# A change to a kernel

A Trainium2 kernel in raw Bass. Each change is traced through the code before it is run; then its result is given, and at the end why.

## The inputs

From the reference program:

~~~python
kernel_name = 'mk_sandwich_d1_jaxref_r4_190b6e'
_drawn_inputs = setup_inputs
def setup_inputs(seed: int=0):
    np.random.seed(seed)
    _w = jnp.asarray
    def _L0_attn_setup():
        import jax, jax.numpy as jnp
        import numpy as np
        H = 16
        def rotate_half(x):
            x1 = x[..., ::2]
            x2 = x[..., 1::2]
            return jnp.concatenate((-x2, x1), axis=-1)
        def rope_cache(n, hd):
            freqs = 10000.0 ** (-jnp.arange(0, hd, 2, dtype=jnp.float32) / hd)
            angles = jnp.arange(n, dtype=jnp.float32)[:, None] * freqs
            sin = jnp.sin(angles)
            cos = jnp.cos(angles)
            sin = jnp.stack([sin, sin], axis=-1).reshape(n, hd)
            cos = jnp.stack([cos, cos], axis=-1).reshape(n, hd)
            return (sin, cos)
        key = jax.random.key(seed)
        k1, k2, k3 = jax.random.split(key, 3)
        dim, inner = (256, 256)
        x = jax.random.normal(k1, (2, 512, dim), dtype=jnp.float32)
        w_qkv = jax.random.normal(k2, (dim, 3 * inner), dtype=jnp.float32) * dim ** (-0.5)
        w_out = jax.random.normal(k3, (inner, dim), dtype=jnp.float32) * inner ** (-0.5)
        b_out = jnp.zeros((dim,), dtype=jnp.float32)
        return {'x': x, 'w_qkv': w_qkv, 'w_out': w_out, 'b_out': b_out}
    _L0_attn_in = _L0_attn_setup()
    def _L0_ffn_setup():
        import jax, jax.numpy as jnp
        import numpy as np
        TOP_K = 2
        key = jax.random.key(seed)
        ks = jax.random.split(key, 7)
        B, L, D, H, E, S = (2, 512, 256, 128, 16, 512)
        s = lambda fan_in: (1.0 / np.sqrt(fan_in)).astype(np.float32)
        return {'x': jax.random.normal(ks[0], (B, L, D), jnp.float32), 'gate_w': jax.random.normal(ks[1], (E, D), jnp.float32) * s(D), 'w1': jax.random.normal(ks[2], (E, H, D), jnp.float32) * s(D), 'w2': jax.random.normal(ks[3], (E, D, H), jnp.float32) * s(H), 'sfc1': jax.random.normal(ks[4], (S, D), jnp.float32) * s(D), 'sfc2': jax.random.normal(ks[5], (S, D), jnp.float32) * s(D), 'sfc3': jax.random.normal(ks[6], (D, S), jnp.float32) * s(S)}
    _L0_ffn_in = _L0_ffn_setup()
    _d = {'L0_attn_x': _L0_attn_in['x'], 'L0_attn_w_qkv': _L0_attn_in['w_qkv'], 'L0_attn_w_out': _L0_attn_in['w_out'], 'L0_attn_b_out': _L0_attn_in['b_out'], 'L0_ffn_gate_w': _L0_ffn_in['gate_w'], 'L0_ffn_w1': _L0_ffn_in['w1'], 'L0_ffn_w2': _L0_ffn_in['w2'], 'L0_ffn_sfc1': _L0_ffn_in['sfc1'], 'L0_ffn_sfc2': _L0_ffn_in['sfc2'], 'L0_ffn_sfc3': _L0_ffn_in['sfc3']}
    _x0 = _d['L0_attn_x']
    _d['L0_attn_x'] = jax.random.normal(jax.random.fold_in(jax.random.key(seed), 1), (8, 512, 256), dtype=_x0.dtype)
    del _x0
    return _d
def setup_inputs(seed=0):
    import zlib
    import numpy as np
    out = dict(_drawn_inputs(seed))
    spreads = {'L0_attn_b_out': (0.0, 0.1)}
    factors = {}
    for name, (base, spread) in spreads.items():
        noise = np.random.default_rng([zlib.crc32(name.encode()), seed]).standard_normal(out[name].shape)
        drawn = base * np.exp(spread * noise) if base else spread * noise
        out[name] = jnp.asarray(drawn.astype(out[name].dtype))
    for name, factor in factors.items():
        out[name] = (out[name] * factor).astype(out[name].dtype)
    return out
~~~

## The kernel

This version passes the check below. Parts that the changes do not touch are left out, as marked.

~~~python
import math
import concourse.bass as bass
from concourse import mybir
from contextlib import ExitStack
B, N, D, H, HD = 8, 512, 256, 16, 16
P = 128
QT = N // P
DC = D // P
GH = 4
ROW = D + 2
PADS = 2 * B * N
NT = B * QT
E, HID = 16, 128
S = 512
SC = S // P
# ... lines 16 to 22 left out
CHUNKS = ALL // N + 2
# ... lines 24 to 28 left out
U32 = mybir.dt.uint32
# ... lines 30 to 33 left out
def attention(nc, ctx, x_in, w_qkv, cos_in, sin_in, ident_in, turns, rows_in, split, later_weights, X, O_rows, ident, pad,
              banks, held_parts, qk, v_first, halves, norm_parts, ahead):
    def sb(name, shape, dt=F32):
        return ctx.enter_context(nc.sbuf_tensor(name, shape, dt))
    def sem(name):
        return ctx.enter_context(nc.semaphore(name))
    w_hi, w_lo, xt_hi, xt_lo = held_parts
    stats, meanvar, vareps, rstd = norm_parts
    cos = sb("cos", [P, QT, HD])
    sin = sb("sin", [P, QT, HD])
# ... lines 44 to 50 stand in the diff
    xn = scratch[:, :].rearrange("p (t d) -> p t d", d=D)
    rope_a, rope_b = scratch[:, 0:2 * D], scratch[:, 2 * D:4 * D]
    v_aug = [v_first, sb("v_aug1", [P, QT, H, 2 * HD])]
    turned_hi = [sb(f"turned_hi{k}", [P, N], F32R) for k in "qk"]
    turned_lo = [sb(f"turned_lo{k}", [P, N], F32R) for k in "qk"]
    q_st = [sb(f"q_st{i}", [P, 4, N], F32R) for i in range(3)]
    k_st = [sb(f"k_st{i}", [P, 4, N], F32R) for i in range(3)]
    probs_all = sb("probs", [P, 4, 2, N])
    probs = [[probs_all[:, 2 * k + p, :, :] for p in range(2)] for k in range(2)]
    w_raw = probs_all[:, 0:2, :, :].rearrange("p a b n -> p (a b n)")[:, 0:DC * 3 * D].rearrange("p (c n) -> p c n", c=DC)
    turned = turns[0:4 * N, :].rearrange("(j k c p a) d -> j k c p (a d)", j=2, k=2, c=2, a=2)
    negmax = [sb(f"negmax{i}", [P, QT, GH]) for i in range(2)]
    parts = sb("parts", [P, 2, 2, 2, QT])
    part_r = sb("part_r", [P, QT, GH], F32R)
    max_rows = sb("max_rows", [GH * 2 * QT, P], F32R)
    turned_av, o_blocks = sb("turned_av", [P, N]), sb("o_blocks", [P, N // 32, 32])
    rden = sb("rden", [P, N // 32])
    score, ring, av, misc = banks[0], banks[1:3], banks[3], banks[4]
    DOUBLE = NGT * 8 - 14
# ... lines 70 to 77 stand in the diff
        sem(x) for x in "var_done rstd_done xn_done xt_ps xth_done xtl_done".split())
    qk_ps, qk_out, v_ps, v_done, rope_part, rope_part_v, rope_sum, qk_done = (
        sem(x) for x in "qk_ps qk_out v_ps v_done rope_part rope_part_v rope_sum qk_done".split())
    turn_ps, high_done, low_done, nat_ps, max_done, nm_hi, nm_done = (
        sem(x) for x in "turn_ps high_done low_done nat_ps max_done nm_hi nm_done".split())
    mt_ps, mt_done, sc_ps, exp_done, av_ps, av_read, rden_done, on_done, o_done = (
        sem(x) for x in "mt_ps mt_done sc_ps exp_done av_ps av_read rden_done on_done o_done".split())
    chunk_high, chunk_low = (sem(x) for x in "chunk_high chunk_low".split())
    chunk_in, chunk_out = ([sem(f"{x}{i}") for i in range(2)] for x in ("chunk_in", "chunk_out"))
    stored, placed = ([sem(f"{x}{k}") for k in "qk"] for x in ("stored", "placed"))
    max_placed = [sem(f"max_placed{i}") for i in range(2)]
    x_v = x_in.rearrange("b (t p) d -> p (b t) d", p=P)
    w_v = w_qkv.rearrange("(c p) n -> p c n", p=P)
    FIRST_CHUNK = 2
    FILLED_AT = (4, 8, 12, 16)
    chunk_at = lambda G: G - FIRST_CHUNK if 0 <= G - FIRST_CHUNK < CHUNKS else None
    LEAD = 14
    ROUNDS = [(G, r) for G in range(-5, NGT) for r in range(8)]
    TAIL = [(NGT, r) for r in range(4)]
    def natural_at(G, r):
        n = G * 8 + r + LEAD
        return (n // 8, n // 4 % 2, n % 4) if 0 <= n < NGT * 8 else None
    def av_at(G, r):
        if r % 2:
            return None
        Ga, kt = (G, r // 2 - 1) if r else (G - 1, QT - 1)
        return (Ga, kt) if 0 <= Ga < NGT else None
    places = [misc[:, :], av[:, :], score[:, 0, :], score[:, 1, :], *(ring[i][:, a, :] for i in range(2) for a in range(2))]
    AHEAD_OF_ROUNDS = [
# ... lines 107 to 113 stand in the diff
    STEADY = {(0, 1): ("v", 4, 0), (0, 5): ("turn", 4, 0), (0, 7): ("turn", 4, 1), (1, 1): ("v", 3, 1), (1, 5): ("xt", 7, 0),
              (1, 7): ("xt", 7, 1), (2, 1): ("turn", 2, 2), (2, 5): ("turn", 2, 3), (2, 7): ("qk", 6, 0), (3, 1): ("qk", 5, 1),
              (3, 5): ("qk", 5, 2), (3, 7): ("qk", 5, 3)}
    def misc_at(G, r):
        if r == 3:
            return ("m", G + 1, 0) if 0 <= G + 1 < NGT else None
        if (G % NG, r) not in STEADY:
            return None
        what, ahead, n = STEADY[G % NG, r]
        b = (G + ahead) // NG
        if not 1 <= b < B or b == 1 and what in ("xt", "qk"):
# ... lines 125 to 128 left out
    def number(Gn, p, t):
        return Gn * 8 + p * 4 + t
    def rope_products(engine, t, raw, a, b, done):
        heads = lambda x: x.rearrange("p (h d) -> p h d", d=HD)
        src = heads(raw)
        c = cos[:, t, :].unsqueeze(1).broadcast_to([P, 2 * H, HD])
        engine.tensor_tensor(heads(a), src, c, ALU.mult).then_inc(done, 1)
        for half in range(2):
# ... lines 137 to 158 stand in the diff
        sp.dma_start(ident[:, :], ident_in).then_inc(tables, 16)
        sp.dma_start(cos[:, :, :], cos_in.rearrange("(t p) d -> p t d", p=P)).then_inc(tables, 16)
        sp.dma_start(sin[:, :, :], sin_in.rearrange("(t p) d -> p t d", p=P)).then_inc(tables, 16)
        sp.dma_start(X[:, QT:2 * QT, :], x_v[:, QT:2 * QT, :]).then_inc(x_second, 16)
        experts_t, w_out, gate_t, b_out = later_weights
        split_v = split.rearrange("c p a k r -> c k p a r")
        def load_chunk(c):
            if c > 1:
                sp.wait_ge(chunk_out[c % 2], 32 * (c // 2))
            if c < CHUNKS - 2:
                sp.dma_start(chunk[c % 2], experts_t[:, c * N:(c + 1) * N]).then_inc(chunk_in[c % 2], 16)
            elif c == CHUNKS - 2:
                heads = w_out.rearrange("(a g d) f -> g a d f", a=2, d=HD)
                for g in range(GH):
                    sp.dma_start(chunk[c % 2][32 * g:32 * g + 32, :], heads[g]).then_inc(chunk_in[c % 2], 16)
            else:
                sp.dma_start(chunk[c % 2][:, 0:D], gate_t).then_inc(chunk_in[c % 2], 16)
                sp.dma_start(chunk[c % 2][:, D:2 * D], b_out[None, :].broadcast_to([P, D])).then_inc(chunk_in[c % 2], 16)
        def store_chunk(c):
            sp.wait_ge(chunk_low, c + 1)
            for k, src in enumerate((chunk_hi[c % 2].bitcast(F32), chunk[c % 2])):
                sp.dma_start(split_v[c, k], src.rearrange("p (a r) -> p a r", r=P)).then_inc(chunk_out[c % 2], 16)
        def store(J, kind):
            for part, (src, done) in enumerate(((turned_hi, high_done), (turned_lo, low_done))):
                sp.wait_ge(done, J * 2 + kind + 1)
                sp.dma_start(turned[J % 2, kind, part], src[kind][:, :].bitcast(F32)).then_inc(stored[kind], 16)
        def place_maxima(G):
            sp.wait_ge(mt_done, G + 1)
# ... lines 187 to 208 stand in the diff
            later = 1 <= b < B
            if turn == 1 and later:
                store(2 * b, 1)
            if turn == 2 and later:
                store(2 * b + 1, 0)
            if 0 <= G + 1 < NGT:
                place_maxima(G + 1)
            if G == -1:
                for b in range(5, B):
                    sp.dma_start(X[:, b * QT:(b + 1) * QT, :], x_v[:, b * QT:(b + 1) * QT, :]).then_inc(x_rest, 16)
            if turn == 1 and later:
                place(sp, 2 * b, 1)
            if turn == 3 and later:
                place(sp, 2 * b + 1, 1)
# ... lines 223 to 228 left out
            if G in FILLED_AT:
                n = E // len(FILLED_AT)
                at = E * REGION + FILLED_AT.index(G) * n * P
                sp.dma_start(rows_in[at:at + n * P, :].rearrange("(s p) d -> p s d", p=P),
                             pad[:, :].unsqueeze(1).broadcast_to([P, n, ROW])).then_inc(filled, 16)
            if turn == 0 and later:
                place(sp, 2 * b, 0)
            if turn == 2 and later:
                store(2 * b + 1, 1)
                place(sp, 2 * b + 1, 0)
            if G == NGT - 4:
                for i in range(2):
                    sp.wait_ge(chunk_out[i], 32 * (CHUNKS // 2))
                sp.wait_ge(v_ps, 2 * B)
                sp.wait_ge(turn_ps, 4 * B)
                sp.wait_ge(av_ps, (B - 1) * NG * QT)
                ahead["sync"](sp)
        sp.wait_ge(filled, 16 * len(FILLED_AT))
# ... lines 247 to 259 stand in the diff
                pool.wait_ge(xn_done, b * QT)
            nc.gpsimd.tensor_tensor(rstd[:, :], vareps[:, :], halves[:, :], ALU.pow).then_inc(rstd_done, 1)
        def rotated(b, t):
            n = b * QT + t
            pool.wait_ge(qk_out, copied(b, t))
            if n > 0:
                pool.wait_ge(qk_done, n)
            if b > 1 and t == 0:
# ... lines 268 to 271 left out
        def rope_add(b, t, elsewhere=len(FIRST_BY_VECTOR)):
            n = b * QT + t
            pool.wait_ge(rope_part, (n - elsewhere) * 3 + 3)
            nc.gpsimd.tensor_tensor(qk[b % 2][:, t, :], rope_a, rope_b, ALU.add).then_inc(qk_done, 1)
        def max_split(Gn):
            of_pairs = lambda x: x[:, :, :].rearrange("p t (r a) -> p t r a", a=2)
            maxima = of_pairs(negmax[Gn % 2])
            part = lambda c: parts[:, :, c, :, :].rearrange("p a r t -> p t r a")
            pool.wait_ge(max_done, Gn * 8 + 8)
            if Gn > 0:
                pool.wait_ge(mt_ps, Gn)
            nc.gpsimd.tensor_copy(of_pairs(part_r), maxima).then_inc(nm_hi, 1)
            pool.wait_ge(nm_hi, Gn + 1)
            nc.gpsimd.tensor_copy(part(0), of_pairs(part_r).bitcast(F32)).then_inc(nm_done, 1)
            nc.gpsimd.tensor_tensor(part(1), maxima, of_pairs(part_r).bitcast(F32), ALU.subtract).then_inc(nm_done, 1)
        def chunk_rest(c):
# ... lines 288 to 294 stand in the diff
        for t in range(QT):
            if t == QT - 1:
                max_split(0)
            rotated(1, t)
            rope_add(1, t)
        for G in range(NGT):
            b = (G + 6) // NG
            if G % NG == 3 and b < B:
# ... lines 303 to 320 left out
    def scalar_engine(act):
        def a_job(b, what, n, bank=misc):
# ... lines 323 to 325 left out
                    act.wait_ge(v_ps, b * 2)
                nc.scalar.copy(xt_hi[:, n, :], bank[:, :]).then_inc(xth_done, 1)
            if what == "qk":
                act.wait_ge(qk_ps, b * QT + n + 1)
                if b * QT + n > 1:
                    act.wait_ge(qk_done, b * QT + n - 1)
                nc.scalar.copy(qk_raw[n % 2][:, :], bank[:, :]).then_inc(qk_out, 1)
            if what == "v":
# ... lines 334 to 339 stand in the diff
            act.wait_ge(turn_ps, J * 2 + kind + 1)
            if J > 0:
                act.wait_ge(stored[kind], 32 * J)
            nc.scalar.copy(turned_hi[kind][:, :], bank[:, :]).then_inc(high_done, 1)
        def misc_job(what, Gm, p):
            if what == "turn":
                turned_high(Gm, p)
            elif what == "m":
# ... lines 348 to 351 left out
            else:
                a_job(Gm, what, p)
        def operand_done():
            act.wait_ge(v_ps, 2 * B)
            act.wait_ge(o_done, 2 * DC)
        act.wait_ge(w_loaded, 16)
        nc.scalar.copy(w_hi[:, :, :], w_raw[:, :, :]).then_inc(w_hi_done, 1)
        act.wait_ge(ones_v, 1)
# ... lines 360 to 366 stand in the diff
        for G, r in ROUNDS:
            if G >= 0:
                R = G * 8 + r
                before = G * QT + r // 2 - 1
                if before > 0:
                    act.wait_ge(av_ps, before)
                for a in range(2):
                    act.wait_ge(sc_ps, R * 2 + a + 1)
                    nc.scalar.activation(probs[r // 2 % 2][r % 2][:, a, :], score_of(R)[:, a, :], ACT.Exp,
                                         scale=HD ** -0.5).then_inc(exp_done, 1)
            if misc_at(G, r):
                misc_job(*misc_at(G, r))
            if (G, r) == (-1, 3):
                what, b, n, place_of = AHEAD_OF_ROUNDS[-1]
                a_job(b, what, n, places[place_of])
            if r == 4 and chunk_at(G - 1) is not None:
                c = chunk_at(G - 1)
                act.wait_ge(chunk_in[c % 2], 16 * (c // 2 + 1 + (0, 3, 1)[max(c - CHUNKS + 3, 0)]))
                nc.scalar.copy(chunk_hi[c % 2], chunk[c % 2]).then_inc(chunk_high, 1)
            ahead["scalar"](act, G, r, operand_done)
    def vector_engine(dve):
# ... lines 388 to 397 left out
        def norm_apply(b, t):
            if t == 0:
                dve.wait_ge(rstd_done, b + 1)
                if b > 0:
                    dve.wait_ge(qk_done, b * QT)
                if b > 0:
                    dve.wait_ge(xt_ps, b * DC)
            nc.vector.tensor_scalar(xn[:, t, :], X[:, b * QT + t, :], meanvar[:, t, 0:1], rstd[:, t:t + 1],
                                    ALU.subtract, ALU.mult).then_inc(xn_done, 1)
# ... lines 407 to 410 left out
        def turned_low(J, kind, bank=misc):
            dve.wait_ge(high_done, J * 2 + kind + 1)
            nc.vector.tensor_tensor(turned_lo[kind][:, :], bank[:, :], turned_hi[kind][:, :].bitcast(F32),
                                    ALU.subtract).then_inc(low_done, 1)
        def row_max(Gn, p, t):
            dve.wait_ge(nat_ps, number(Gn, p, t) + 1)
            if t == 0 and p == 0 and Gn > 1:
                dve.wait_ge(nm_done, (Gn - 1) * 2)
            nc.vector.tensor_reduce(negmax[Gn % 2][:, t, 2 * p:2 * p + 2], ring[t % 2][:, :, :], AX.X, ALU.max,
                                    negate=True).then_inc(max_done, 1)
        def turn_values(Gn):
            dve.wait_ge(av_ps, Gn * QT + QT)
            if Gn > 0:
                dve.wait_ge(on_done, Gn)
            nc.vector.transpose(turned_av[:, :], av[:, :]).then_inc(av_read, 1)
            dve.wait_ge(av_read, Gn + 1)
            nc.vector.reciprocal(rden[:, :], turned_av[:, HD::2 * HD]).then_inc(rden_done, 1)
        def normalise(Gn):
            half = Gn % 2
            dve.wait_ge(rden_done, Gn + 1)
            if Gn > 1 and half == 0:
                dve.wait_ge(o_done, Gn // 2)
            nc.vector.tensor_tensor(
                o_blocks[:, :, half * HD:(half + 1) * HD],
                turned_av[:, :].rearrange("p (q j) -> p q j", j=2 * HD)[:, :, 0:HD],
                rden[:, :].unsqueeze(2).broadcast_to([P, N // 32, HD]), ALU.mult).then_inc(on_done, 1)
        def turn_back(Gn):
            b, c = Gn // NG, Gn % NG // 2
            dve.wait_ge(on_done, Gn + 1)
# ... lines 440 to 454 stand in the diff
        for t in range(QT):
            norm_stats(1, t)
        norm_aggregate(1)
        dve.wait_ge(tables, 48)
        for i, t in enumerate(FIRST_BY_VECTOR):
            dve.wait_ge(qk_ps, t + 1)
            if i > 1:
                dve.wait_ge(rope_sum, i - 1)
            pa, pb = (probs[1][i % 2][:, k, :] for k in range(2))
            rope_products(nc.vector, t, places[2 + t], pa, pb, rope_part_v)
            dve.wait_ge(rope_part_v, i * 3 + 3)
            nc.vector.tensor_tensor(qk[0][:, t, :], pa, pb, ALU.add).then_inc(rope_sum, 1)
# ... lines 467 to 469 left out
        for t in range(QT):
            norm_apply(1, t)
        for what, J, n, place_of in AHEAD_OF_ROUNDS[DC:]:
            if what == "xt":
                xt_low(J, n, places[place_of])
            if what == "turn":
                turned_low(J, n, places[place_of])
        for G, r in ROUNDS + TAIL:
# ... lines 478 to 490 left out
            if norm_at(G) == 2 and r == 0:
                dve.wait_ge(x_third, 16 * 3)
            if norm_at(G) == 5 and r == 0:
                dve.wait_ge(x_rest, 16 * (B - 5))
# ... lines 495 to 498 left out
            if norm_at(G) is not None and r == 7:
                for t in range(QT):
                    norm_apply(norm_at(G), t)
            ahead["vector"](dve, G, r)
    def tensor_engine(pe):
        def a_job(b, what, n, bank=misc):
# ... lines 505 to 511 left out
            if what == "qk":
                if n == 0:
                    pe.wait_ge(xtl_done, b * DC + DC)
                tiles, cols, width = [n], slice(0, 2 * D), 2 * D
            else:
                tiles, cols, width = [2 * n, 2 * n + 1], slice(2 * D, 3 * D), D
            terms = [(k, t, c, x, w) for k, t in enumerate(tiles) for c in range(DC)
                     for x, w in ((xt_lo, w_hi), (xt_hi, w_lo), (xt_hi, w_hi))]
            for j, (k, t, c, x, w) in enumerate(terms):
                last = nc.tensor.matmul(bank[:, k * width:(k + 1) * width], x[:, c, t * P:(t + 1) * P], w[:, c, cols],
                                        start=j == 0, stop=j == len(terms) - 1, skip_group_check=True)
            last.then_inc(qk_ps if what == "qk" else v_ps, 1)
        def misc_free(job):
            if job not in MISC_BEFORE:
                pe.wait_ge(qk_out, copied(1, 2))
                return
            what, Gm, n = MISC_BEFORE[job]
            if what == "turn":
                pe.wait_ge(low_done, Gm * 2 + n + 1)
            elif what == "m":
                pe.wait_ge(mt_done, Gm + 1)
            elif what == "xt":
                pe.wait_ge(xtl_done, Gm * DC + n + 1)
            elif what == "qk":
# ... lines 536 to 538 left out
        def turn_job(J, kind, bank=misc):
            b, half = J // 2, J % 2
            pe.wait_ge(qk_done, b * QT + QT)
            for t in range(QT):
                last = nc.tensor.transpose(bank[:, t * P:(t + 1) * P], qk[b % 2][:, t, (2 * kind + half) * P:(2 * kind + half + 1) * P],
                                           ident[:, :])
            last.then_inc(turn_ps, 1)
        def misc_job(job):
            what, Gm, p = job
            misc_free(job)
            if what == "turn":
                turn_job(Gm, p)
            elif what == "m":
                pe.wait_ge(nm_done, Gm * 2 + 2)
                nc.tensor.transpose(misc[0:GH * 2 * QT, 0:P], parts[:, :, :, :, :].rearrange("p a c r t -> p (a c r t)"),
                                    ident[:, :]).then_inc(mt_ps, 1)
            else:
                a_job(Gm, what, p)
# ... lines 557 to 563 stand in the diff
                pe.wait_ge(low_done, 4)
            q, k = operands(Gn, p)
            half = ring[t % 2]
            for a in range(2):
                rows = slice(64 * a, 64 * a + 48)
                last = nc.tensor.matmul(half[:, a, :], q[rows, t * P:(t + 1) * P], k[rows, :],
                                        start=True, stop=True)
            last.then_inc(nat_ps, 1)
        def scores(G, p, kt, a):
# ... lines 573 to 577 left out
            elif R > DOUBLE:
                pe.wait_ge(exp_done, R * 2 - 3 + a)
            elif R > 0:
                pe.wait_ge(exp_done, R * 2 - 1 + a)
            elif a == 0:
                pe.wait_ge(qk_out, copied(1, 1))
            q, k = operands(G, p)
            rows = slice(64 * a, 64 * a + 64)
            nc.tensor.matmul(score_of(R)[:, a, :], k[rows, kt * P:(kt + 1) * P], q[rows, :], start=True, stop=True).then_inc(sc_ps, 1)
        def attend(G, kt):
# ... lines 588 to 590 left out
                pe.wait_ge(v_done, b * 2 + 1)
                if G == 0:
                    pe.wait_ge(qk_out, copied(1, 3))
                if G > 0:
                    pe.wait_ge(av_read, G)
            if kt == QT // 2:
                pe.wait_ge(v_done, b * 2 + 2)
            for i in range(GH):
# ... lines 599 to 604 stand in the diff
        def job_ahead(what, b, n, place_of):
            if what == "qk" and b == 0 and n == 0:
                pe.wait_ge(w_split, 1)
            if what == "xt" and b == 1:
                pe.wait_ge(v_done, n + 1)
            if what == "turn":
# ... lines 611 to 618 stand in the diff
            if natural_at(G, r):
                natural_scores(*natural_at(G, r))
            if 0 <= G < NGT:
                scores(G, r % 2, r // 2, 1)
            if av_at(G, r):
# ... lines 624 to 631 stand in the diff
def run_block(nc, sync=None, gpsimd=None, scalar=None, vector=None, tensor=None):
    with nc.Block() as block:
        if sync:
            block.sync(sync)
        if gpsimd:
            block.gpsimd(gpsimd)
        if scalar:
            block.scalar(scalar)
# ... lines 640 to 643 left out
def products(nc, out_ap, pieces, first=True, last=True):
    n = 3 * len(pieces)
    terms = [pair for st, mv in pieces for pair in ((st[1], mv[0]), (st[0], mv[1]), (st[0], mv[0]))]
    for k, (a, b) in enumerate(terms):
# ... lines 648 to 653 left out
def feed_forward(nc, ctx, iota_in, upper_in, split, rows_in, rows_out, out, X, O_rows, ident, pad, before):
    def sb(name, shape, dt=F32):
        return ctx.enter_context(nc.sbuf_tensor(name, shape, dt))
    def sem(name):
        return ctx.enter_context(nc.semaphore(name))
# ... lines 659 to 662 left out
    turned_o = [sb(f"{x}1", [P, DC, N], F32R) for x in ("t_hi", "t_lo")]
# ... lines 664 to 668 left out
    base, power, result = (sb("row_" + x, [P, 2, QT]) for x in ("base", "power", "result"))
    with ExitStack() as for_attention:
        qk = [for_attention.enter_context(nc.sbuf_tensor(f"qk{i}", [P, QT, 2 * D], F32)) for i in range(2)]
        v_first = for_attention.enter_context(nc.sbuf_tensor("v_aug0", [P, QT, H, 2 * HD], F32))
    shared = sb("shared", [P, (ALL - S1) // P, 2, P], F32R)
    wide_bank = lambda name: ctx.enter_context(nc.psum_tensor(name, [P, 2, N], F32))
    banks = [wide_bank("scores"), wide_bank("ring0"), wide_bank("ring1")]
    banks += [ctx.enter_context(nc.psum_tensor(x, [P, N], F32)) for x in ("av", "misc")]
    pairs = projected[:, :, :, :].rearrange("p k c n -> p (k c n)")
    upper_r, ones_r, ident_r = (pairs[:, 4 * N + i * P:4 * N + (i + 1) * P] for i in range(3))
    small = pairs[:, 0:2 * N * 2].rearrange("p (a k r) -> p a k r", k=2, r=P)
# ... lines 680 to 682 left out
    split_v = split.rearrange("c p a k r -> p c a k r")
# ... lines 684 to 688 left out
    asem = lambda name: sem("a_" + name)
    tr_s, hi_s, lo_s, a_s, g_s, silu_s, h_s, hh_s, hl_s, y_s, kept_s = (
        sem("shared_" + x) for x in "tr hi lo a g silu h hh hl y kept".split())
    sums_s, ag_s, var_s, pow_s, nmr_s, z_s, held = (sem("norm_" + x) for x in "sums ag var pow nmr z held".split())
    ROWS = [0, 2, 4, 6, 7, 1, 3, 5]
    EARLY = 5
    small_in, shared_in, consts_in, consts, masks, set_s = (asem(x) for x in "small_in shared_in consts_in consts masks set".split())
    oh_s, ol_s, proj_s, z1_s, x2_s, xt_s, xh_s, xl_s = (
        asem(x) for x in "oh ol proj z1 x2 xt xh xl".split())
    gate_s, lt_s, lg_s, gap_s, ratio_s, taken_s, route_s, both_s, wts_s, rank_s, slot_s = (
        asem(x) for x in "gate lt lg gap ratio taken route both wts rank slot".split())
    first_rows, copied, scattered = ([asem(f"{x}{i}") for i in range(2)] for x in ("first_rows", "copied", "scattered"))
    total_s, summed_s, table_s, end_s, inverse_s, counts_s, turned_s, zeroed, weights_in = (
        asem(x) for x in "total summed table end inverse counts turned zeroed weights_in".split())
    WO, GW, BIAS = 0, DC * D, DC * D + DC * P
    LAST = B + 1
    def ring_jobs():
# ... lines 706 to 708 left out
        return [job for job in order if live(job[1])] + [("total", 0, 0), ("turn", 0, 0)]
    RING = {job: n for n, job in enumerate(ring_jobs())}
    RING_AT = ring_jobs()
    ring_of = lambda job: ring[RING[job] % 2]
# ... lines 713 to 719 left out
    def operand_free(engine, b):
        if b == B - 1:
            engine.wait_ge(proj_s, 2 * B)
        else:
            if b > 1:
                engine.wait_ge(gate_s, b - 1)
            if b % 2 == 0 and b > 0:
                engine.wait_ge(g_s, b // 2 * SC)
    def ring_free(pe, job):
        n = RING[job]
        if n < 2:
            return
        kind, b, c = RING_AT[n - 2]
        if kind == "xt":
            pe.wait_ge(xl_s, b * DC + c + 1)
        elif kind == "gate":
            pe.wait_ge(lt_s, b + 1)
        elif kind == "l":
            pe.wait_ge(taken_s, b + 1)
        elif kind == "rank":
# ... lines 740 to 749 left out
    def project(pe, s, both=(0, 1)):
# ... lines 751 to 755 left out
        for k in both:
            if s > 0:
                pe.wait_ge(z1_s, s * QT - 2 + 2 * k)
            for t in (2 * k, 2 * k + 1):
                cols = slice(t * P, (t + 1) * P)
                out_ap = bank_y[k][:, t % 2 * D:(t % 2 + 1) * D]
                for j, bias in enumerate(part(small, BIAS, D)):
# ... lines 763 to 771 left out
    def powers(pool, s):
# ... lines 773 to 781 left out
        nc.gpsimd.tensor_tensor(result[:, lo:hi, :], base[:, lo:hi, :], power[:, lo:hi, :], ALU.pow).then_inc(ratio_s, 1)
# ... lines 783 to 835 left out
    def second_statistics(dve, s):
# ... lines 837 to 839 left out
        statistics(dve, s, 1, lambda t: X[:, s * QT + t, :], base[:, 0, :])
# ... lines 841 to 846 left out
    def ahead_sync(sp):
        sp.dma_start(small.rearrange("p (c a) k r -> p c a k r", a=SC).bitcast(F32), split_v[:, CHUNKS - 2:CHUNKS]).then_inc(small_in, 16)
        sp.dma_start(whole_of(shared), split_v[:, S1 // N:CHUNKS - 2]).then_inc(shared_in, 16)
    def ahead_constants():
        nc.gpsimd.memset(halves[:, :], -0.5)
        nc.gpsimd.memset(base[:, :, :], math.e)
# ... lines 853 to 883 left out
    before(banks, [projected[:, 0, :, :], projected[:, 1, :, :], *turned_o], qk, v_first, halves,
# ... lines 885 to 889 left out
    first_loaded = [sem(f"loaded{i}") for i in range(2)]
    first_tiles = pairs[:, 0:2 * 2 * ROW].bitcast(F32).rearrange("p (i f d) -> p i f d", f=2, d=ROW)
    with ExitStack() as sub:
        sbt = lambda name, shape, dt=F32: sub.enter_context(nc.sbuf_tensor("a_" + name, shape, dt))
        upper = sbt("upper", [P, P])[:, :]
        iota = sbt("iota", [P, E])
        places = sbt("places", [P, NT + 1])
        spare = experts[:, (W2 + E * D - 2 * N) // P:(W2 + E * D) // P, :, :].rearrange("p a k r -> p (a k r)").rearrange("p (k c n) -> p k c n", k=2, c=DC)
        t_hi = [sbt("t_hi0", [P, DC, N], F32R), turned_o[0], spare[:, 0, :, :]]
        t_lo = [sbt("t_lo0", [P, DC, N], F32R), turned_o[1], spare[:, 1, :, :]]
        silu, h_hi, h_lo = ([sbt(f"{x}{i}", [P, N], dt) for i in range(2)] for x, dt in (("silu", F32), ("h_hi", F32R), ("h_lo", F32R)))
        lt = sbt("lt", [E, N])
        top, topi, ids = sbt("top", [P, QT, 8]), sbt("topi", [P, QT, 8], U32), sbt("ids", [P, QT, 2])
        den = sbt("den", [P, QT])
        extra = sbt("extra", [P, NT, 2])
        second_rows = [sbt(f"second_rows{i}", [P, 2, ROW]) for i in range(2)]
# ... lines 906 to 908 left out
        slots_i = sbt("slots_i", [P, NT, 2], U32)
# ... lines 910 to 915 left out
        def sync(sp):
            sp.dma_start(upper, upper_in).then_inc(consts_in, 16)
            sp.dma_start(iota[:, :], iota_in).then_inc(consts_in, 16)
            whole = whole_of(experts)
            for b in range(B):
# ... lines 921 to 925 left out
                if b == 0:
                    sp.wait_ge(consts, 3)
                for i in range(2):
# ... lines 929 to 932 left out
                    sp.dma_start(second_rows[i][:, :, D:ROW], extra[:, t:t + 2, :]).then_inc(copied[i], 16)
# ... lines 934 to 936 left out
            for e in range(E):
                at = sp.snap(at_r[e], min_val=e * REGION, max_val=(e + 1) * REGION - P)
                sp.dma_start(rows_in[bass.ds(at, P), :], pad[:, :]).then_inc(zeroed, 16)
# ... lines 940 to 954 left out
        def gpsimd(pool):
            nc.gpsimd.iota(O_rows[:, :, D + 1:ROW].bitcast(U32), pattern=[[P, NT], [0, 1]], base=0, channel_multiplier=1).then_inc(consts, 1)
            nc.gpsimd.iota(extra[:, :, 1:2].bitcast(U32), pattern=[[P, NT], [0, 1]], base=NT * P, channel_multiplier=1).then_inc(consts, 1)
            nc.gpsimd.iota(numbers[:, 0:NT], pattern=[[P, NT]], base=0, channel_multiplier=0)
            nc.gpsimd.iota(numbers[:, NT:NT + 1], pattern=[[0, 1]], base=0, channel_multiplier=1).then_inc(consts, 1)
            pool.wait_ge(consts, 3)
# ... lines 961 to 1039 left out
        def vector(dve):
# ... lines 1041 to 1060 left out
            def choices(b):
# ... lines 1062 to 1064 left out
                nc.vector.tensor_tensor(hot[b % 2][:, :, :], iota[:, :].unsqueeze(1).broadcast_to([P, 2 * QT, E]),
                                        ids[:, :, :].rearrange("p t k -> p (t k)").unsqueeze(2).broadcast_to([P, 2 * QT, E]),
# ... lines 1067 to 1088 left out
            def slot_rows(b):
# ... lines 1090 to 1093 left out
                nc.vector.tensor_tensor(chosen[:, :, :].rearrange("p (t k) e -> p t k e", k=2),
                                        hot[b % 2][:, :, :].rearrange("p (t k) e -> p t k e", k=2),
                                        rank.unsqueeze(2).broadcast_to([P, QT, 2, E]), ALU.mult).then_inc(table_s, 1)
# ... lines 1097 to 1106 left out
            def counts():
                dve.wait_ge(total_s, 1)
                after(nc.vector.tensor_copy(total[:, :], ring_of(("total", 0, 0))[:, 0:E]))
                nc.vector.scalar_tensor_tensor(counts_i[:, :], iota[0:1, :], float(REGION), total[0:1, :], ALU.mult, ALU.add).then_inc(counts_s, 1)
            def ends():
                after(nc.vector.tensor_tensor(wide[:, :, :], total[:, :].unsqueeze(2).broadcast_to([P, E, NT]),
                                              places[:, 0:NT].unsqueeze(1).broadcast_to([P, E, NT]), ALU.is_gt))
                after(nc.vector.tensor_reduce(needed[:, :], wide[:, :, :], AX.X, ALU.add))
                after(nc.vector.tensor_copy(end[0][:, :], needed[:, :]))
                for i, shift in enumerate((1, 2, 4, 8)):
# ... lines 1117 to 1119 left out
            def owners():
                step = places[:, NT:NT + 1]
                after(nc.vector.tensor_scalar(delta[:, :], needed[:, :], float(-P), float(REGION), ALU.mult, ALU.add))
                after(nc.vector.tensor_tensor(passed[:, 0, :], step.broadcast_to([P, E]), end[0][:, :], ALU.is_ge))
# ... lines 1124 to 1127 left out
            def tables():
# ... lines 1129 to 1131 left out
            dve.wait_ge(consts, 3)
            nc.vector.tensor_copy(places[:, :], numbers[:, :]).then_inc(set_s, 1)
# ... lines 1134 to 1168 left out
            tables()
# ... lines 1170 to 1255 left out
    with ExitStack() as sub:
        sbt = lambda name, shape, dt=F32: sub.enter_context(nc.sbuf_tensor("m_" + name, shape, dt))
        msem = lambda name: sub.enter_context(nc.semaphore("m_" + name))
        PAIRS = TILES // 2
        LOADS, HELD = 9, 4
        loaded = first_loaded + [msem(f"loaded{i}") for i in range(len(first_loaded), LOADS)]
        sent = [msem(f"sent{i}") for i in range(LOADS)]
        xt_s, xhi_s, xlo_s, mh_s, pre_s, msilu_s, gt_s, ghi_s, glo_s, my_s, scaled_s = (
            msem(x) for x in "xt xhi xlo h pre silu gt ghi glo y scaled".split())
        x_out, added, pair_s, whole_s, res_s, last_out, shifted = (msem(x) for x in "x_out added pair whole res last_out shifted".split())
        two = lambda name, shape, dt=F32: [sbt(f"{name}{i}", shape, dt) for i in range(2)]
        early_rows = pairs[:, 0:5 * 2 * ROW].bitcast(F32).rearrange("p (i f d) -> p i f d", f=2, d=ROW)
        rows = [early_rows[:, i, :, :] for i in range(5)] + [sbt(f"rows{i}", [P, 2, ROW])[:, :, :] for i in range(5, LOADS)]
        y = [sbt(f"y{i}", [P, 2, D]) for i in range(HELD)]
        h_hi, h_lo = two("h_hi", [P, N], F32R), two("h_lo", [P, N], F32R)
# ... lines 1271 to 1275 left out
        silu = [g_all[:, :, :, :].rearrange("p i f r -> p (i f r)"), sbt("silu", [P, N])]
# ... lines 1277 to 1284 left out
        moe_v = rows_out[0:PADS, :].rearrange("(k b t p) d -> k b p t d", k=2, b=B, p=P)
# ... lines 1286 to 1289 left out
        NORM_AT = {M0 + q: j for j, q in enumerate((3, 4, 5, 6, 7, 8, 9))}
# ... lines 1291 to 1296 left out
        def all_sent(engine):
            for i in range(LOADS):
                engine.wait_ge(sent[i], sends(i))
        def sync(sp):
            AT = 16
            at_r = [sp.alloc_register(name=f"row_at{j}") for j in range(AT)]
            for s in range(PAIRS):
# ... lines 1304 to 1307 left out
                for f in range(2 if s >= len(first_loaded) else 0):
                    at = sp.snap(at_r[(2 * s + f) % AT], min_val=0, max_val=RECORDS - P)
                    sp.dma_start(rows[s % LOADS][:, f, :], rows_in[bass.ds(at, P), :]).then_inc(loaded[s % LOADS], 16)
# ... lines 1311 to 1314 left out
            for j, b in enumerate(ROWS):
# ... lines 1316 to 1324 left out
        def gpsimd(pool):
# ... lines 1326 to 1336 left out
            for s in range(PAIRS):
                for f in range(2):
                    pool.wait_ge(scaled_s, 2 * s + f + 1)
                    nc.gpsimd.indirect_dma_start(
                        out=rows_out, out_offset=bass.IndirectOffsetOnAxis(ap=rows[s % LOADS][:, f, D + 1:ROW].bitcast(U32), axis=0),
                        in_=y[s % HELD][:, f, :], in_offset=None, bounds_check=PADS - 1, oob_is_err=False).then_inc(sent[s % LOADS], 16)
# ... lines 1343 to 1353 left out
        def scalar(act):
# ... lines 1355 to 1378 left out
            for s in STEPS:
# ... lines 1380 to 1393 left out
                if of(o):
# ... lines 1395 to 1397 left out
                    for f in range(2):
                        nc.scalar.activation(y[o % HELD][:, f, :], bank_o[o % 2][:, f, :], ACT.Copy,
                                             scale=rows[o % LOADS][:, f, D:D + 1]).then_inc(scaled_s, 1)
# ... lines 1401 to 1503 left out
        def tensor(pe):
# ... lines 1505 to 1526 left out
            def second(m):
# ... lines 1528 to 1531 left out
                elif n == 0:
# ... lines 1533 to 1538 left out
            for s in STEPS:
# ... lines 1540 to 1543 left out
                if of(x):
# ... lines 1545 to 1547 left out
                    for f in range(2):
                        for c in range(DC):
                            last = nc.tensor.transpose(bank_x[x % 2][:, f, c, :], rows[x % LOADS][:, f, c * P:(c + 1) * P], ident[:, :])
# ... lines 1551 to 1558 left out
                if of(s):
# ... lines 1560 to 1562 left out
                    for f in range(2):
                        at = expert_of(2 * s + f)
                        terms = [(x_part, c) for c in range(DC) for x_part in (x_lo, x_hi)]
                        for k, (x_part, c) in enumerate(terms):
# ... lines 1567 to 1572 left out
                if of(o):
# ... lines 1574 to 1576 left out
                    for f in range(2):
                        at = expert_of(2 * o + f)
                        for k, (a, w) in enumerate(((g_lo, 0), (g_hi, 1), (g_hi, 0))):
# ... lines 1580 to 1592 left out
def transformer_layer(nc, x, w_qkv, w_out, b_out, gate_t, experts_t, cos, sin, ident_in, iota,
                      upper, steps, rows128, rows_in, rows_out, out):
    with ExitStack() as ctx:
        X = ctx.enter_context(nc.sbuf_tensor("X", [P, NT, D], F32))
        O_rows = ctx.enter_context(nc.sbuf_tensor("O", [P, NT, ROW], F32))
        pad = ctx.enter_context(nc.sbuf_tensor("pad", [P, ROW], F32))
        ident = ctx.enter_context(nc.sbuf_tensor("identity", [P, P], F32))
        records = nc.dram_tensor("records", (RECORDS, ROW), F32, kind="Internal").ap()
        split = nc.dram_tensor("split", (CHUNKS, P, SC, 2, P), F32, kind="Internal").ap()
        def before(banks, held_parts, qk, v_first, halves, norm_parts, ahead):
            with ExitStack() as sub:
                sync, gpsimd, scalar, vector, tensor = attention(
                    nc, sub, x, w_qkv, cos, sin, ident_in, rows_in, records, split, (experts_t, w_out, gate_t, b_out), X, O_rows,
                    ident, pad, banks, held_parts, qk, v_first, halves, norm_parts, ahead)
                run_block(nc, sync, gpsimd, scalar, vector, tensor)
        with ExitStack() as sub:
            feed_forward(nc, sub, iota, upper, split, records, rows_out, out, X, O_rows, ident, pad, before)
def kernel(L0_attn_x, L0_attn_w_qkv, L0_attn_w_out, L0_attn_b_out, L0_ffn_gate_w, L0_ffn_w1, L0_ffn_w2,
# ... lines 1611 to 1614 left out
    def rows(a):
# ... lines 1616 to 1621 left out
    freqs = np.float32(10000.0) ** (-np.arange(0, HD, 2, dtype=np.float32) / np.float32(HD))
    angles = np.arange(N, dtype=np.float32)[:, None] * freqs
    sin = np.repeat(np.sin(angles), 2, axis=1).astype(np.float32)
    sin[:, 0:HD // 2] *= -1
    inputs = {
        "x": np.asarray(L0_attn_x),
        "w_qkv": np.asarray(L0_attn_w_qkv),
        "w_out": rows(L0_attn_w_out),
        "b_out": np.asarray(L0_attn_b_out),
        "gate_t": rows(gate),
        "experts_t": np.concatenate([
            w1.reshape(E, HID, DC, P).transpose(3, 0, 2, 1).reshape(P, -1),
            w2.transpose(2, 0, 1).reshape(P, -1),
            rows(np.asarray(L0_ffn_sfc1).T), rows(np.asarray(L0_ffn_sfc2).T), rows(np.asarray(L0_ffn_sfc3).T)], axis=1),
# ... lines 1636 to 1641 left out
        "iota": np.tile(np.arange(E, dtype=np.float32), (P, 1)),
    }
    nc = bacc.Bacc("TRN2", target_bir_lowering=False, num_devices=1)
    aps = {k: nc.dram_tensor("in_" + k, a.shape, mybir.dt.from_np(a.dtype), kind="ExternalInput").ap()
           for k, a in inputs.items()}
    out = nc.dram_tensor("out", (B, N, D), F32, kind="ExternalOutput").ap()
    rows_in, rows_out = (nc.dram_tensor(name, (TILES * P, D), F32, kind="Internal").ap() for name in ("rows_in", "rows_out"))
# ... lines 1649 to 1651 left out
~~~

## The check

Each version is built for the chip and then run in the instruction-level simulator with its race detector on. The run must end, and the outputs must be finite and agree with the reference within bounds. A version can fail by a data race, a semaphore race, a deadlock, NaN or inf, wrong values, a read of memory that it has not written, or a refusal by the build. The simulator fills memory that was never written with NaN and refuses most reads of bytes that still belong to an earlier tile.

## Change 1, to the kernel above

~~~diff
--- before.py
+++ after.py
@@ -44,7 +44,6 @@
     late = O_rows[:, NT - 4:NT, :].rearrange("p t d -> p (t d)")
     chunk = [sb("chunk", [P, N])[:, :], late[:, 0:N]]
     chunk_hi = [sb("chunk_hi", [P, N], F32R)[:, :], late[:, N:2 * N].bitcast(F32R)]
-    one_rows, zero_rows = chunk[0][0:HD, :], chunk_hi[0][0:HD, :].bitcast(F32)
     O = O_rows[:, :, 0:D]
     qk_raw = [sb(f"qk_raw{i}", [P, 2 * D]) for i in range(2)]
     scratch = sb("scratch", [P, QT * D])
@@ -70,8 +69,8 @@
     def score_of(R):
         return ring[0] if R > DOUBLE and R % 2 else score
     held = sem("held")
-    filled, x_first, x_second, x_third, x_rest, w_loaded, tables = (
-        sem(x) for x in "filled x_first x_second x_third x_rest w_loaded tables".split())
+    first_rows_set, filled, x_first, x_second, x_third, x_rest, w_loaded, tables = (
+        sem(x) for x in "first_rows_set filled x_first x_second x_third x_rest w_loaded tables".split())
     w_hi_done, w_split, consts, rows_set, ones_v, stats_done, aggr_done = (
         sem(x) for x in "w_hi_done w_split consts rows_set ones_v stats_done aggr_done".split())
     var_done, rstd_done, xn_done, xt_ps, xth_done, xtl_done = (
@@ -107,7 +106,6 @@
         ("xt", 0, 0, 0), ("xt", 0, 1, 1), ("qk", 0, 0, 2), ("qk", 0, 1, 3), ("qk", 0, 2, 4), ("qk", 0, 3, 5), ("v", 0, 0, 0), ("v", 0, 1, 1),
         ("turn", 0, 0, 6), ("turn", 0, 1, 7), ("xt", 1, 0, 0), ("xt", 1, 1, 1), ("turn", 1, 0, 4), ("turn", 1, 1, 5),
         ("qk", 1, 0, 2), ("qk", 1, 1, 3), ("qk", 1, 2, 0), ("qk", 1, 3, 1)]
-    LAST_AHEAD = (-2, 3)
     FIRST_BY_VECTOR = (1, 2, 3)
     def copied(b, t):
         return b * QT + t + 1 - len(FIRST_BY_VECTOR) * min(b, 1)
@@ -137,22 +135,26 @@
             cols = slice(8 * half, 8 * half + 8)
             engine.tensor_tensor(heads(b)[:, :, cols], src[:, :, 1 - half::2],
                                  sin[:, t, cols].unsqueeze(1).broadcast_to([P, 2 * H, 8]), ALU.mult).then_inc(done, 1)
-    def wait_placed(engine, J, kind):
-        engine.wait_ge(placed[kind], 16 * 6 * (J + 1))
+    def wait_placed(engine, J, kind, half=1):
+        engine.wait_ge(placed[kind], 16 * 6 * (J + 2 if J or half else 1))
     def operands(G, p):
         return (st[G // 2 % 3][:, G % 2 * 2 + p, :] for st in (q_st, k_st))
     def norm_at(G):
         b = (G + 8) // NG
         return b if G % NG == 0 and 2 <= b < B else None
-    def place(engine, J, kind):
+    def place(engine, J, kind, of_heads=slice(0, 4)):
         engine.wait_ge(stored[kind], 32 * (J + 1))
-        if J >= 3:
+        if J == 0:
+            engine.wait_ge(first_rows_set, 2)
+        elif J < 3:
+            engine.wait_ge(rows_set, 2 * J)
+        else:
             engine.wait_ge(sc_ps, (J - 3) * 32 + 32)
         st = (q_st, k_st)[kind][J % 3]
         for off, part in ((0, 0), (16, 1 - kind), (32, kind)):
             heads = turned[J % 2, kind, part].rearrange("(h a d) n -> a d h n", a=2, d=HD)
             for a in range(2):
-                engine.dma_start(st[64 * a + off:64 * a + off + HD, :, :].bitcast(F32), heads[a]).then_inc(placed[kind], 16)
+                engine.dma_start(st[64 * a + off:64 * a + off + HD, of_heads, :].bitcast(F32), heads[a][:, of_heads, :]).then_inc(placed[kind], 16)
     def sync_engine(sp):
         sp.dma_start(X[:, 0:QT, :], x_v[:, 0:QT, :]).then_inc(x_first, 16)
         sp.dma_start(w_raw[:, :, :], w_v).then_inc(w_loaded, 16)
@@ -187,22 +189,17 @@
             for a in range(2):
                 sp.dma_start(q_st[G // 2 % 3][64 * a + 48:64 * a + 50, G % 2 * 2:G % 2 * 2 + 2, :].bitcast(F32),
                              max_rows[4 * QT * a:4 * QT * (a + 1), :].bitcast(F32)).then_inc(max_placed[G % 2], 16)
-        sp.wait_ge(consts, 1)
-        for i in range(3):
-            for st, rows in ((q_st, zero_rows), (k_st, one_rows)):
-                for a in range(2):
-                    sp.dma_start(st[i][64 * a + 48:64 * a + 64, :, :].bitcast(F32),
-                                 rows.unsqueeze(1).broadcast_to([HD, 4, N])).then_inc(rows_set, 16)
-        sp.wait_ge(rows_set, 16 * 12)
         for b in range(2, 5):
             sp.dma_start(X[:, b * QT:(b + 1) * QT, :], x_v[:, b * QT:(b + 1) * QT, :]).then_inc(x_third, 16)
         for kind in range(2):
             store(0, kind)
-        place(sp, 0, 0)
+        for half in range(2):
+            place(sp, 0, 0, slice(2 * half, 2 * half + 2))
+        wait_placed(sp, 0, 1, 0)
+        place(sp, 0, 1, slice(2, 4))
         for kind in range(2):
             store(1, kind)
         place(sp, 1, 0)
-        wait_placed(sp, 0, 1)
         place(sp, 1, 1)
         for G in range(-1, NGT):
             turn, b = G % NG, (G + NG) // NG
@@ -247,13 +244,12 @@
     def gpsimd_engine(pool):
         ahead["constants"]()
         nc.gpsimd.memset(pad[:, 0:D + 1], 0.0)
-        nc.gpsimd.iota(pad[:, D + 1:ROW].bitcast(U32), pattern=[[0, 1]], base=PADS, channel_multiplier=1)
-        nc.gpsimd.memset(zero_rows, 0.0)
-        nc.gpsimd.memset(one_rows, 1.0).then_inc(consts, 1)
-        for i in range(2):
-            last = nc.gpsimd.memset(v_aug[i][:, :, :, :], 1.0)
-        last.then_inc(ones_v, 1)
-        pool.wait_ge(ones_v, 1)
+        nc.gpsimd.iota(pad[:, D + 1:ROW].bitcast(U32), pattern=[[0, 1]], base=PADS, channel_multiplier=1).then_inc(consts, 1)
+        nc.gpsimd.memset(v_aug[0][:, :, :, :], 1.0).then_inc(ones_v, 1)
+        def constant_rows(i):
+            nc.gpsimd.memset(q_st[i][:, :, :].bitcast(F32), 0.0).then_inc(rows_set, 1)
+            nc.gpsimd.memset(k_st[i][:, :, :].bitcast(F32), 1.0).then_inc(rows_set, 1)
+        constant_rows(1)
         def row_scale(b):
             pool.wait_ge(var_done, b + 1)
             if b > 0:
@@ -288,7 +284,10 @@
             pool.wait_ge(chunk_high, c + 1)
             nc.gpsimd.tensor_tensor(chunk[c % 2], chunk[c % 2], chunk_hi[c % 2].bitcast(F32), ALU.subtract).then_inc(chunk_low, 1)
         pool.wait_ge(tables, 48)
+        pool.wait_ge(consts, 1)
         row_scale(0)
+        constant_rows(2)
+        nc.gpsimd.memset(v_aug[1][:, :, :, :], 1.0).then_inc(ones_v, 1)
         rotated(0, 0)
         rope_add(0, 0, 0)
         row_scale(1)
@@ -334,6 +333,8 @@
                 act.wait_ge(v_ps, b * 2 + n + 1)
                 if b > 1 and n == 0:
                     act.wait_ge(av_ps, (b - 1) * NG * QT)
+                if b == 1 and n == 0:
+                    act.wait_ge(ones_v, 2)
                 nc.scalar.copy(v_aug[b % 2][:, 2 * n:2 * n + 2, :, 0:HD].rearrange("p t h d -> p (t h) d"),
                                bank[:, :].rearrange("p (h d) -> p h d", d=HD)).then_inc(v_done, 1)
         def turned_high(J, kind, bank=misc):
@@ -360,7 +361,7 @@
         for what, b, n, place_of in AHEAD_OF_ROUNDS[:-1]:
             if what == "turn":
                 if (b, n) == (1, 0):
-                    place(act, 0, 1)
+                    place(act, 0, 1, slice(0, 2))
                 turned_high(b, n, places[place_of])
             elif what != "qk" or b > 0 or n not in FIRST_BY_VECTOR:
                 a_job(b, what, n, places[place_of])
@@ -440,15 +441,17 @@
             if Gn == NGT - NG + 1:
                 dve.wait_ge(chunk_out[1], 32 * (CHUNKS // 2))
             nc.vector.transpose(turned_rows(O, b, c), o_blocks[:, :, :].rearrange("p (a q) j -> p a (q j)", a=2)).then_inc(o_done, 1)
+        nc.vector.memset(q_st[0][:, :, :].bitcast(F32), 0.0).then_inc(first_rows_set, 1)
+        nc.vector.memset(k_st[0][:, :, :].bitcast(F32), 1.0).then_inc(first_rows_set, 1)
         dve.wait_ge(x_first, 16)
         for t in range(QT):
             norm_stats(0, t)
         norm_aggregate(0)
+        for t in range(QT):
+            norm_apply(0, t)
         dve.wait_ge(w_hi_done, 1)
         nc.vector.tensor_tensor(w_lo[:, :, :], w_raw[:, :, :], w_hi[:, :, :].bitcast(F32),
                                 ALU.subtract).then_inc(w_split, 1)
-        for t in range(QT):
-            norm_apply(0, t)
         for c in range(DC):
             xt_low(0, c, places[c])
         dve.wait_ge(x_second, 16)
@@ -557,7 +560,7 @@
         def natural_scores(Gn, p, t):
             if t == 0:
                 for kind in range(2):
-                    wait_placed(pe, Gn // 2, kind)
+                    wait_placed(pe, Gn // 2, kind, Gn % 2)
             if number(Gn, p, t) > 1:
                 pe.wait_ge(max_done, number(Gn, p, t) - 1)
             elif number(Gn, p, t) == 0:
@@ -599,6 +602,11 @@
                 last = nc.tensor.matmul(av[32 * i:32 * i + 32, :], v_aug[b % 2][:, kt, g * GH + i, :],
                                         probs[kt % 2][i // 2][:, i % 2, :], start=kt == 0, stop=kt == QT - 1)
             last.then_inc(av_ps, 1)
+        def keep_awake(times):
+            for _ in range(times):
+                nc.tensor.matmul(places[7][:, 0:D], pad[:, 0:P], pad[:, 0:D], start=True, stop=True)
+        pe.wait_ge(consts, 1)
+        keep_awake(12)
         pe.wait_ge(w_hi_done, 1)
         pe.wait_ge(tables, 48)
         pe.wait_ge(xn_done, QT)
@@ -611,8 +619,10 @@
                 turn_job(b, n, places[place_of])
             else:
                 a_job(b, what, n, places[place_of])
-        for job in AHEAD_OF_ROUNDS[:-1]:
+        for i, job in enumerate(AHEAD_OF_ROUNDS):
             job_ahead(*job)
+            if i == DC - 1:
+                keep_awake(4)
         for G, r in ROUNDS:
             if 0 <= G < NGT:
                 scores(G, r % 2, r // 2, 0)
@@ -624,8 +634,6 @@
                 attend(*av_at(G, r))
             if misc_at(G, r):
                 misc_job(misc_at(G, r))
-            if (G, r) == LAST_AHEAD:
-                job_ahead(*AHEAD_OF_ROUNDS[-1])
             ahead["tensor"](pe, G, r, lambda: pe.wait_ge(max_done, NGT * 8))
         attend(NGT - 1, QT - 1)
     return sync_engine, gpsimd_engine, scalar_engine, vector_engine, tensor_engine
~~~

### Trace

1. The hunks in order.
- `one_rows`/`zero_rows`, views of `chunk[0]` and `chunk_hi[0]`, go.
- Semaphore `first_rows_set` is added.
- `LAST_AHEAD` goes.
- `wait_placed` gains `half`. `place` gains `of_heads` and waits on `first_rows_set` (J=0) or `rows_set` (J=1, 2).
- In sync, the `consts` wait, the 12 constant-row DMAs and their `rows_set` wait go. Placement of J=0 is split by heads.
- In gpsimd, `consts` moves to the pad iota. `constant_rows(1)`, `constant_rows(2)` and `v_aug[1]` are memset, and the wait on `ones_v` goes.
- Scalar gets an `ones_v` wait of 2 for b=1, and places only heads 0:2 of k.
- Vector memsets `q_st[0]` and `k_st[0]`, and `norm_apply(0)` moves before `w_lo`.
- Tensor gets the new `natural_scores` wait and `keep_awake` into `places[7]`, and the last job ahead moves before ROUNDS.

2. Counts on `placed[kind]`. One `place` is 3 offsets × 2 values of a = 6 DMAs, or 96.
- J=0 is now two calls: 96 after heads 0:2, 192 after heads 2:4. J=1 brings 288, and J in general 96(J+2).
- `16 * 6 * (J + 2 if J or half else 1)` gives 96 for J=0 half 0, 192 for J=0 half 1, 288 for J=1, and 864 for J=7. These agree.
- Heads: `operands` takes index `G % 2 * 2 + p`, so G=0 reads heads 0, 1 and G=1 reads 2, 3. PE waits with `Gn % 2`, so half matches heads.
- AP shapes: destination [16, 2, 512]; source `heads[a][:, of_heads, :]` is [d, h, n] = [16, 2, 512]. Equal.

3. Can the wait for 96 be met by increments of the second half?
- For k: the scalar queue issues heads 0:2. Sync executes `wait_placed(sp, 0, 1, 0)` (96) before `place(sp, 0, 1, slice(2, 4))`, so nothing else can meet 96. J=1 for k follows on sync's queue.
- For q: sync issues both halves back to back, with no wait between. PE's `placed[0] >= 96` can be pending while 12 DMAs are in flight. The Trainium skill's DMA page says completion is not FIFO per issuing engine and warns about two in-flight DMAs on one semaphore. On silicon this is a real weakness.
- Does the check count it? In the version that passes, `place(sp, 0, 0)` was followed by `store(1, ·)` and `place(sp, 1, 0)`. Nothing there waited on `placed[0]`, and PE waited for 96. `store(1, ·)` waits only for `high_done` and `low_done` of J=1, which depend on `stored`, not on `placed`. So 96 could already be met there by J=1 increments from the same sync queue, and that version was accepted. Only the cross-queue case (scalar against sync) was guarded, as now. The suspicion stays as a residual risk, of a kind already accepted.

4. Does sync's earlier wait for `placed[1] >= 96` deadlock? It needs scalar to reach `place(act, 0, 1, slice(0, 2))`, just before `turned_high(1, 0)`. That needs `stored[1] >= 32`, from `store(0, 1)`, which sync issued earlier, and `first_rows_set >= 2`, from vector's first two instructions. Scalar's preceding jobs (xt of b=1) need `X` of the second batch, loaded at the start of sync. `store(1, ·)` comes after and is needed by nobody before. No cycle.

5. Constant rows: who writes, who reads.
- J=0: vector memsets all of `q_st[0]` to 0 and `k_st[0]` to 1. Both placers wait for 2.
- J=1: gpsimd's first `constant_rows(1)` brings `rows_set` to 2. J=2: `constant_rows(2)` brings 4. The waits `2 * J` are 2 and 4.
- All increments come from one engine in order, so a count names its instructions.
- `place_maxima(0)` writes rows 48:50 of `q_st[0]` at G=-1, after sync's wait. Maxima of slots 1 and 2 follow `place(sp, 1, ·)` and `place(sp, 2, ·)`.
- `scores` reads 64 rows: 0–47 placed, 48–49 maxima (q) or ones (k), 50–63 the memset. q zeros times k ones leaves the same sum as before.
- J=3 reuses slot 0 after `sc_ps >= 32`, and the constants stay.

6. Waits that went with the removed block.
- Sync reads `pad` at G=4 for `filled`, formerly behind `consts`. It has now waited for `rows_set >= 2` in `place(sp, 1, 0)`, and those memsets follow the pad memset and iota on gpsimd. Closed.
- Gpsimd's `halves`: written in `ahead["constants"]`, read in `row_scale(0)`. The new `pool.wait_ge(consts, 1)` stands between, on an instruction later than the memset. Closed.
- `chunk[0]` and `chunk_hi[0]` no longer hold constants, so the chunk loads lose a writer rather than gain a hazard.

7. `v_aug`. Scalar waits for `ones_v >= 1` before b=0. For b=1, `STEADY[(0, 1)]` gives `("v", 4, 0)` at G=0, i.e. b=1, n=0, first; n=1 comes at G=3. The wait of 2 at n=0 covers both. PE reads `v_aug[1]` after `v_done`, hence after the memset. Closed.

8. Vector's reorder. `norm_apply(0, 0)` waits for `rstd_done >= 1`. Gpsimd gets there after `var_done`, which vector's `norm_aggregate(0)` gives earlier. Gpsimd does not wait for `w_split`. PE's qk job still waits for `w_split`. Closed.

9. `keep_awake`. Operands are `pad[:, 0:128]` and `pad[:, 0:256]`, fp32 in SBUF, memset over 0:257; `pe.wait_ge(consts, 1)` precedes. The output is 256 fp32 of `places[7]` = `ring[1][:, 1, :]`, 1 KiB in one bank. Next writer of that bank: `("turn", 0, 1, 7)`, also PE, which the skill's PSUM page says lands in issue order. Its readers wait for `turn_ps`. The second call after job 1 is still before that turn. No reader overlaps it.

10. The last job ahead, `("qk", 1, 3, 1)`, now runs before the rounds and writes `places[1]` = `av`.
- Previous user: `("xt", 1, 1, 1)`, read by scalar and vector. `qk` with n=0 of b=1 waits for `xtl_done >= 4`, so vector's subtraction is done, and PE goes in order to n=3.
- Reader: scalar at (-1, 3) waits for `qk_ps >= 8`. `qk_ps` order is unchanged.
- Next writer of `av`: `attend(0, 0)`, after `qk_out >= copied(1, 3)`. Closed.

11. DRAM reuse: `store(2, ·)` overwrites `turned[0]`, read by both halves of J=0. PE waits for 192 on both kinds at Gn=1, which is n=8, at (-1, 2). `("turn", 4, 0)` comes at (0, 5), and its `high_done` gates `store(2, 0)`. All reads are over by then.

12. Weighing. No count, shape or order fails outright. The riskiest new access is PE's read of heads 0:2 of `q_st[0]` behind `placed[0] >= 96` with a second batch in flight. It rests on same-queue increments from sync, a pattern the earlier version already had between J=0 and J=1; `wait_placed(sp, 0, 1, 0)` closes the cross-queue case. The forecast is a pass, with a semaphore race as the main alternative.

Verdict before the run: it passes the check (chance of passing: 83 in 100).

### Result

The version failed with a semaphore race.

~~~text
SemaphoreRace: PE (I-4183) waits for semaphore $212 placedq >= 96, which can be met by SP (I-71) (incremented it to 16), SP (I-72) (incremented it to 32), SP (I-73) (incremented it to 48), SP (I-74) (incremented it to 64), SP (I-75) (incremented it to 80), SP (I-76) (incremented it to 96) and also by SP (I-79) (incremented it to 112), SP (I-80) (incremented it to 128), SP (I-81) (incremented it to 144), SP (I-82) (incremented it to 160), SP (I-83) (incremented it to 176), SP (I-84) (incremented it to 192): on hardware the wait may pass after either.
~~~

## Trying a fix

Step 3 found the fault and then dismissed it: PE's `placedq >= 96` for G=0 counts SP I-71 to I-76, heads 0:2, while I-79 to I-84, heads 2:4, are uncounted and unordered. The q halves need the wait that the k halves already have.

~~~diff
--- before.py
+++ after.py
@@ -194,6 +194,7 @@
         for kind in range(2):
             store(0, kind)
-        for half in range(2):
-            place(sp, 0, 0, slice(2 * half, 2 * half + 2))
+        place(sp, 0, 0, slice(0, 2))
+        wait_placed(sp, 0, 0, 0)
+        place(sp, 0, 0, slice(2, 4))
         wait_placed(sp, 0, 1, 0)
         place(sp, 0, 1, slice(2, 4))
~~~

Sync issues heads 2:4 only after the six counted DMAs have brought 96, so every uncounted increment follows them. The new wait needs only DMAs already issued, so it adds no cycle. The count of 192 is unchanged; J=1 placements still wait for `stored` counts from stores issued after both halves, as q did in the passing version. The main risk is that this does not order the k increments, or that another fault was hidden. Chance of passing: 82 in 100.

The patched version passed the check.

The run confirms that ordering q's two halves removes the reported race; the patched version was not run on a chip. The added `wait_placed(sp, 0, 0, 0)` cures the fault. It gives up the overlap of q's two half placements and holds back sync's later DMAs as well. The forecast's main risk, that the k increments stay unordered, was not open: `wait_placed(sp, 0, 1, 0)` already stood before sync's half of k.

## Why change 1 failed

For a wait for at least a count, an uncounted increment is safe when it is ordered after the wait or after the increments that the wait counted. Issue from one queue gives neither: the Trainium skill's page "DMA: Bandwidth & Descriptors" says that the engines of a DMA finish independently, and that two DMAs in flight on one semaphore can fill a count before the first has landed.

Before the change the whole of q's J=0 placement supplied the 96. The next increments on `placed[0]` came from `place(sp, 1, 0)`, which first waits for `stored[0] >= 64`, and so for the completion of `store(1, 0)`, issued after that placement. The second half of J=0 waits only for `stored[0] >= 32` and `first_rows_set >= 2`, both already met when the first half was issued.

A chip could be harmed: the page reports such waits passing early, with stale data read. PE could then read rows of `q_st[0]` still holding the memset's zeros. Not run on a chip.

The trace in hindsight. Step 3 found the exact pair and even the skill's warning, then set it aside as a residual risk because the earlier version seemed to allow the same. That comparison was false: it overlooked that `engine.wait_ge(stored[kind], 32 * (J + 1))` asks for 64 at J=1, and so for a store that sync issued after the J=0 placement. Likely this ordered the two batches for the checker; no message says so. The `wait_placed(sp, 0, 1, 0)` before k's second half, with no twin for q, was a further sign, and the patched version adds that twin.

Step 12 repeated the error by calling same-queue increments an accepted pattern. Step 2's arithmetic is right, but agreeing totals do not show who supplies them. Step 7 misplaces one job: `STEADY[(1, 1)]` is `("v", 3, 1)`, so n=1 of b=1 comes at G=1, not G=3; it still follows n=0, so its conclusion holds.

To carry over. When a DMA batch is split so that a consumer may start on the first part, check that a wait on the partial count can be met by the first part's increments alone. A wait that was already met when the first part was issued does not separate the two.
